# Routed experts rebuilt as a top-2 block dispatch: rows scattered to DRAM, expert chosen per block at run time, results gathered back

A Trainium2 kernel in Tile, reviewed for correctness before it was run.

## The reference

~~~python
import numpy as np
import jax
import jax.numpy as jnp
def _softmax(x, axis=-1):
    return jax.nn.softmax(x, axis=axis)
def _gelu(x):
    return jax.nn.gelu(x, approximate=True)
def _silu(x):
    return jax.nn.silu(x)
def _sigmoid(x):
    return jax.nn.sigmoid(x)
def _layernorm(x, axis=-1, eps=1e-05):
    m = jnp.mean(x, axis=axis, keepdims=True)
    v = jnp.var(x, axis=axis, keepdims=True)
    return (x - m) / jnp.sqrt(v + eps)
def _scatter_add(tgt, idx, src, axis=0):
    return tgt.at[idx].add(src)
def _segment_sum(src, seg, n):
    return jax.ops.segment_sum(src, seg, n)
kernel_name = 'mk_seq_postln_d1_jaxref_r4_e660eb'
def setup_inputs(seed: int=0):
    np.random.seed(seed)
    _w = jnp.asarray
    def _L0_attn_setup():
        import jax, jax.numpy as jnp
        import numpy as np
        import math
        EPS = 1e-05
        K = 4
        N = 16
        def _causal_depthwise_conv(x, w, b):
            c = x.shape[-1]
            y = jax.lax.conv_general_dilated(x, w, window_strides=(1,), padding=[(K - 1, 0)], dimension_numbers=('NWC', 'WIO', 'NWC'), feature_group_count=c)
            return y + b
        key = jax.random.key(seed)
        b, l, d = (1, 512, 256)
        di = 2 * d
        dt_rank = math.ceil(d / 16)
        ks = jax.random.split(key, 8)
        s = 0.02
        return {'x': jax.random.normal(ks[0], (b, l, d), jnp.float32), 'norm_scale': jnp.ones((d,), jnp.float32), 'w_in': jax.random.normal(ks[1], (d, 4 * d), jnp.float32) * s, 'conv_w': jax.random.normal(ks[2], (K, 1, di), jnp.float32) * 0.2, 'conv_b': jnp.zeros((di,), jnp.float32), 'A_log': jax.random.normal(ks[3], (di, N), jnp.float32) * 0.5, 'D': jax.random.normal(ks[4], (di,), jnp.float32) * 0.1, 'w_xproj': jax.random.normal(ks[5], (di, dt_rank + 2 * N), jnp.float32) * s, 'w_dt': jax.random.normal(ks[6], (dt_rank, di), jnp.float32) * s, 'b_dt': jnp.zeros((di,), jnp.float32), 'w_out': jax.random.normal(ks[7], (di, d), jnp.float32) * s}
    _L0_attn_in = _L0_attn_setup()
    def _L0_ffn_setup():
        import jax, jax.numpy as jnp
        import numpy as np
        D, H, O, E, TOPK = (256, 1024, 256, 8, 2)
        B, S = (4, 256)
        key = jax.random.key(seed)
        ks = jax.random.split(key, 12)
        std = 0.02
        return {'hidden_states': jax.random.normal(ks[0], (B, S, D), dtype=jnp.float32), 'norm_weight': jnp.ones((D,), dtype=jnp.float32), 'router_w': jax.random.normal(ks[1], (E, D), dtype=jnp.float32) * std, 'sw1': jax.random.normal(ks[2], (D, H), dtype=jnp.float32) * (1.0 / np.sqrt(D)), 'sb1': jnp.zeros((H,), dtype=jnp.float32), 'sw2': jax.random.normal(ks[3], (H, O), dtype=jnp.float32) * (1.0 / np.sqrt(H)), 'sb2': jnp.zeros((O,), dtype=jnp.float32), 'ew1': jax.random.normal(ks[4], (E, D, H), dtype=jnp.float32) * (1.0 / np.sqrt(D)), 'eb1': jnp.zeros((E, H), dtype=jnp.float32), 'ew2': jax.random.normal(ks[5], (E, H, O), dtype=jnp.float32) * (1.0 / np.sqrt(H)), 'eb2': jnp.zeros((E, O), dtype=jnp.float32)}
    _L0_ffn_in = _L0_ffn_setup()
    _d = {'L0_attn_x': _L0_attn_in['x'], 'L0_attn_norm_scale': _L0_attn_in['norm_scale'], 'L0_attn_w_in': _L0_attn_in['w_in'], 'L0_attn_conv_w': _L0_attn_in['conv_w'], 'L0_attn_conv_b': _L0_attn_in['conv_b'], 'L0_attn_A_log': _L0_attn_in['A_log'], 'L0_attn_D': _L0_attn_in['D'], 'L0_attn_w_xproj': _L0_attn_in['w_xproj'], 'L0_attn_w_dt': _L0_attn_in['w_dt'], 'L0_attn_b_dt': _L0_attn_in['b_dt'], 'L0_attn_w_out': _L0_attn_in['w_out'], 'L0_ffn_norm_weight': _L0_ffn_in['norm_weight'], 'L0_ffn_router_w': _L0_ffn_in['router_w'], 'L0_ffn_sw1': _L0_ffn_in['sw1'], 'L0_ffn_sb1': _L0_ffn_in['sb1'], 'L0_ffn_sw2': _L0_ffn_in['sw2'], 'L0_ffn_sb2': _L0_ffn_in['sb2'], 'L0_ffn_ew1': _L0_ffn_in['ew1'], 'L0_ffn_eb1': _L0_ffn_in['eb1'], 'L0_ffn_ew2': _L0_ffn_in['ew2'], 'L0_ffn_eb2': _L0_ffn_in['eb2']}
    _x0 = _d['L0_attn_x']
    _d['L0_attn_x'] = jax.random.normal(jax.random.fold_in(jax.random.key(seed), 1), (4, 1024, 256), dtype=_x0.dtype)
    del _x0
    return _d
def reference(L0_attn_x, L0_attn_norm_scale, L0_attn_w_in, L0_attn_conv_w, L0_attn_conv_b, L0_attn_A_log, L0_attn_D, L0_attn_w_xproj, L0_attn_w_dt, L0_attn_b_dt, L0_attn_w_out, L0_ffn_norm_weight, L0_ffn_router_w, L0_ffn_sw1, L0_ffn_sb1, L0_ffn_sw2, L0_ffn_sb2, L0_ffn_ew1, L0_ffn_eb1, L0_ffn_ew2, L0_ffn_eb2):
    def _L0_attn_ref(x, norm_scale, w_in, conv_w, conv_b, A_log, D, w_xproj, w_dt, b_dt, w_out):
        import jax, jax.numpy as jnp
        import numpy as np
        import math
        EPS = 1e-05
        K = 4
        N = 16
        def _causal_depthwise_conv(x, w, b):
            c = x.shape[-1]
            y = jax.lax.conv_general_dilated(x, w, window_strides=(1,), padding=[(K - 1, 0)], dimension_numbers=('NWC', 'WIO', 'NWC'), feature_group_count=c)
            return y + b
        dt_rank = w_dt.shape[0]
        h = x * jax.lax.rsqrt(jnp.mean(x * x, axis=-1, keepdims=True) + EPS) * norm_scale
        h = h @ w_in
        xs, res = jnp.split(h, 2, axis=-1)
        res = jax.nn.silu(res)
        xs = jax.nn.silu(_causal_depthwise_conv(xs, conv_w, conv_b))
        proj = xs @ w_xproj
        delta, B, C = jnp.split(proj, [dt_rank, dt_rank + N], axis=-1)
        delta = jax.nn.softplus(delta @ w_dt + b_dt)
        A = -jnp.exp(A_log)
        deltaA = jnp.exp(delta[..., None] * A)
        deltaBx = (delta * xs)[..., None] * B[:, :, None, :]
        def combine(e_i, e_j):
            a_i, b_i = e_i
            a_j, b_j = e_j
            return (a_i * a_j, a_j * b_i + b_j)
        _, ys = jax.lax.associative_scan(combine, (deltaA, deltaBx), axis=1)
        y = jnp.einsum('blcn,bln->blc', ys, C)
        out = (y + xs * D) * res
        return x + out @ w_out
    def _L0_ffn_ref(hidden_states, norm_weight, router_w, sw1, sb1, sw2, sb2, ew1, eb1, ew2, eb2):
        import jax, jax.numpy as jnp
        import numpy as np
        D, H, O, E, TOPK = (256, 1024, 256, 8, 2)
        B, S = (4, 256)
        b, s, d = hidden_states.shape
        var = jnp.mean(jnp.square(hidden_states), axis=-1, keepdims=True)
        normed = hidden_states * jax.lax.rsqrt(var + 1e-08) * norm_weight
        shared = jnp.maximum(normed @ sw1 + sb1, 0.0) @ sw2 + sb2
        flat = normed.reshape(-1, d)
        T = flat.shape[0]
        probs = jax.nn.sigmoid(flat @ router_w.T)
        scores, idx = jax.lax.top_k(probs, TOPK)
        w = scores / (jnp.sum(scores, axis=-1, keepdims=True) + 1e-06)
        comb = jnp.zeros((T, E), dtype=flat.dtype)
        comb = comb.at[jnp.arange(T)[:, None], idx].add(w)
        h = jnp.maximum(jnp.einsum('td,edh->teh', flat, ew1) + eb1[None, :, :], 0.0)
        eo = jnp.einsum('teh,eho->teo', h, ew2) + eb2[None, :, :]
        routed = jnp.einsum('teo,te->to', eo, comb)
        return shared + routed.reshape(b, s, -1)
    x = L0_attn_x
    x = _layernorm(x + _L0_attn_ref(x, L0_attn_norm_scale, L0_attn_w_in, L0_attn_conv_w, L0_attn_conv_b, L0_attn_A_log, L0_attn_D, L0_attn_w_xproj, L0_attn_w_dt, L0_attn_b_dt, L0_attn_w_out), axis=-1)
    x = _layernorm(x + _L0_ffn_ref(x, L0_ffn_norm_weight, L0_ffn_router_w, L0_ffn_sw1, L0_ffn_sb1, L0_ffn_sw2, L0_ffn_sb2, L0_ffn_ew1, L0_ffn_eb1, L0_ffn_ew2, L0_ffn_eb2), axis=-1)
    return x
_drawn_inputs = setup_inputs
def setup_inputs(seed=0):
    import zlib
    import numpy as np
    out = dict(_drawn_inputs(seed))
    spreads = {'L0_attn_norm_scale': (1.0, 0.6),
     'L0_attn_conv_b': (0.0, 0.8),
     'L0_attn_b_dt': (0.0, 0.8),
     'L0_ffn_norm_weight': (1.0, 0.2),
     'L0_ffn_sb1': (0.0, 0.1),
     'L0_ffn_sb2': (0.0, 0.1),
     'L0_ffn_eb1': (0.0, 0.1),
     'L0_ffn_eb2': (0.0, 0.1)}
    factors = {'L0_attn_w_in': 8.0,
     'L0_attn_conv_w': 8.0,
     'L0_attn_A_log': 8.0,
     'L0_attn_D': 8.0,
     'L0_attn_w_xproj': 8.0,
     'L0_attn_w_dt': 8.0,
     'L0_attn_w_out': 8.0}
    for name, (base, spread) in spreads.items():
        noise = np.random.default_rng([zlib.crc32(name.encode()), seed]).standard_normal(out[name].shape)
        drawn = base * np.exp(spread * noise) if base else spread * noise
        out[name] = jnp.asarray(drawn.astype(out[name].dtype))
    for name, factor in factors.items():
        out[name] = (out[name] * factor).astype(out[name].dtype)
    return out
~~~

## The kernel before

This version passed the check below.

~~~python
from contextlib import ExitStack
import concourse.bass as bass
import concourse.tile as tile
from concourse import mybir
from concourse.masks import make_identity
from concourse._compat import with_exitstack
F32 = mybir.dt.float32
AF = mybir.ActivationFunctionType
ALU = mybir.AluOpType
AX = mybir.AxisListType
P = 128
NSEQ, SEQ, D = 4, 1024, 256
DI = 2 * D
N = 16
R = 16
K = 4
H = 1024
E = 8
TOPK = 2
TC = 512
NCH = SEQ // TC
TT = TC // P
KD = D // P
KB = DI // P
HB = H // P
NPROJ = R + 2 * N
CW, CB, CD, CDT, CA = 0, K, K + 1, K + 2, K + 3
NCHAN = K + 3 + N
SHARED = E
@with_exitstack
def mamba_moe_kernel(
    ctx: ExitStack,
    tc: tile.TileContext,
    x: bass.AP,
    norms: bass.AP,
    w_in: bass.AP,
    chan: bass.AP,
    w_xproj: bass.AP,
    w_dt: bass.AP,
    w_out: bass.AP,
    router: bass.AP,
    b1: bass.AP,
    b2: bass.AP,
    sw1: bass.AP,
    sw2: bass.AP,
    ew1: bass.AP,
    ew2: bass.AP,
    out: bass.AP,
):
    nc = tc.nc
    const = ctx.enter_context(tc.tile_pool(name="const", bufs=1))
    small = ctx.enter_context(tc.tile_pool(name="small", bufs=3))
    one = ctx.enter_context(tc.tile_pool(name="one", bufs=1))
    two = ctx.enter_context(tc.tile_pool(name="two", bufs=2))
    hid = ctx.enter_context(tc.tile_pool(name="hid", bufs=HB + HB // 2))
    ps_mix = ctx.enter_context(tc.tile_pool(name="ps_mix", bufs=4, space=bass.MemoryType.PSUM))
    ps_up = ctx.enter_context(tc.tile_pool(name="ps_up", bufs=2, space=bass.MemoryType.PSUM))
    ps_dn = ctx.enter_context(tc.tile_pool(name="ps_dn", bufs=2, space=bass.MemoryType.PSUM))
    def load_x(b, c):
        t = two.tile([P, TT, D], F32, tag="x", name=f"x_{b}_{c}")
        nc.sync.dma_start(t, x[b, c * TC : (c + 1) * TC, :].rearrange("(t p) d -> p t d", p=P))
        return t
    first_x = load_x(0, 0)
    norms_sb = const.tile([P, 2, KD], F32, tag="norms", name="norms_sb")
    nc.sync.dma_start(norms_sb, norms)
    w_in_sb = const.tile([P, KD, 2 * DI], F32, tag="w_in", name="w_in_sb")
    nc.sync.dma_start(w_in_sb, w_in.rearrange("(k p) m -> p k m", p=P))
    chan_sb = const.tile([P, KB, NCHAN], F32, tag="chan", name="chan_sb")
    nc.sync.dma_start(chan_sb, chan.rearrange("(k p) m -> p k m", p=P))
    w_xp_sb = const.tile([P, KB, NPROJ], F32, tag="w_xp", name="w_xp_sb")
    nc.sync.dma_start(w_xp_sb, w_xproj.rearrange("(k p) m -> p k m", p=P))
    w_dt_sb = const.tile([R, DI], F32, tag="w_dt", name="w_dt_sb")
    nc.sync.dma_start(w_dt_sb, w_dt)
    w_out_sb = const.tile([P, KB, D], F32, tag="w_out", name="w_out_sb")
    nc.sync.dma_start(w_out_sb, w_out.rearrange("(k p) m -> p k m", p=P))
    router_sb = const.tile([P, KD, E], F32, tag="router", name="router_sb")
    nc.sync.dma_start(router_sb, router.rearrange("(k p) e -> p k e", p=P))
    b1_sb = const.tile([P, E + 1, HB], F32, tag="b1", name="b1_sb")
    nc.sync.dma_start(b1_sb, b1)
    b2_sb = const.tile([E + 1, D], F32, tag="b2", name="b2_sb")
    nc.sync.dma_start(b2_sb, b2)
    ident = const.tile([P, P], F32, tag="ident", name="ident")
    make_identity(nc, ident)
    before = const.tile([P, E, E], F32, tag="before", name="before")
    nc.gpsimd.memset(before, 1.0)
    nc.gpsimd.affine_select(
        out=before,
        in_=before,
        pattern=[[1, E], [-1, E]],
        compare_op=ALU.is_gt,
        fill=0.0,
        base=0,
        channel_multiplier=0,
    )
    a_sb = chan_sb[:, :, CA : CA + N]
    nc.scalar.activation(a_sb, a_sb, AF.Exp)
    nc.vector.tensor_scalar(a_sb, a_sb, -1.0, None, ALU.mult)
    state = const.tile([P, KB, N], F32, tag="state", name="state")
    halo = const.tile([P, KB, K - 1], F32, tag="halo", name="halo")
    def rsqrt(v, eps, name):
        ve = small.tile([P, TT], F32, tag="ve", name=f"ve_{name}")
        nc.vector.tensor_scalar(ve, v, eps, None, ALU.add)
        ln = small.tile([P, TT], F32, tag="ln", name=f"ln_{name}")
        nc.scalar.activation(ln, ve, AF.Ln)
        y = small.tile([P, TT], F32, tag="y0", name=f"y0_{name}")
        nc.scalar.activation(y, ln, AF.Exp, scale=-0.5)
        t = small.tile([P, TT], F32, tag="nt", name=f"nt_{name}")
        nc.vector.tensor_tensor(t, y, y, ALU.mult)
        nc.vector.tensor_tensor(t, t, ve, ALU.mult)
        nc.vector.tensor_scalar(t, t, -0.5, 1.5, ALU.mult, ALU.add)
        r = small.tile([P, TT], F32, tag="rstd", name=f"rstd_{name}")
        nc.vector.tensor_tensor(r, y, t, ALU.mult)
        return r
    def stats(src, name):
        mv = small.tile([P, TT, 2], F32, tag="mv", name=f"mv_{name}")
        for t in range(TT):
            st = small.tile([P, 6], F32, tag="bnst", name=f"bnst_{name}_{t}")
            nc.vector.bn_stats(st, src[:, t, :])
            nc.vector.bn_aggr(mv[:, t, :], st)
        return mv
    def rms_rstd(src, eps, name):
        mv = stats(src, name)
        ms = small.tile([P, TT], F32, tag="ms", name=f"ms_{name}")
        nc.vector.tensor_tensor(ms, mv[:, :, 0], mv[:, :, 0], ALU.mult)
        nc.vector.tensor_tensor(ms, ms, mv[:, :, 1], ALU.add)
        return rsqrt(ms, eps, name)
    def normed_T(src, rstd, which, dst, name):
        hn = one.tile([P, TT, D], F32, tag="hn", name=f"hn_{name}")
        for t in range(TT):
            nc.vector.tensor_scalar(hn[:, t, :], src[:, t, :], rstd[:, t : t + 1], None, ALU.mult)
        for k in range(KD):
            pt = ps_mix.tile([P, TC], F32, tag="mix", name=f"pt_{name}_{k}")
            for t in range(TT):
                nc.tensor.transpose(
                    pt[:, t * P : (t + 1) * P], hn[:, t, k * P : (k + 1) * P], ident
                )
            nc.scalar.activation(
                dst[:, k, :], pt, AF.Identity, scale=norms_sb[:, which, k : k + 1]
            )
    def layernorm(src, dst, name):
        mv = stats(src, name)
        rstd = rsqrt(mv[:, :, 1], 1e-5, name)
        for t in range(TT):
            nc.vector.tensor_scalar(
                dst[:, t, :], src[:, t, :], mv[:, t, 0:1], rstd[:, t : t + 1],
                ALU.subtract, ALU.mult,
            )
    def mixer(b, xs_in, made):
        acc = two.tile([P, NCH * TT, D], F32, tag="acc", name=f"acc_{b}")
        x1T = two.tile([P, KD, SEQ], F32, tag="x1T", name=f"x1T_{b}")
        comb = two.tile([P, NCH * TT, E + 1], F32, tag="comb", name=f"comb_{b}")
        combT = one.tile([E + 1, SEQ], F32, tag="combT", name=f"combT_{b}")
        made[b] = (acc, x1T, comb, combT)
        nc.gpsimd.memset(comb[:, :, E : E + 1], 1.0)
        for c in range(NCH):
            s = f"{b}_{c}"
            x_sb = xs_in.pop((b, c))
            nxt = (b, c + 1) if c + 1 < NCH else (b + 1, 0)
            if nxt[0] < NSEQ:
                xs_in[nxt] = load_x(*nxt)
            rstd = rms_rstd(x_sb, 1e-5, f"r1_{s}")
            hT = one.tile([P, KD, TC], F32, tag="hT", name=f"hT_{s}")
            normed_T(x_sb, rstd, 0, hT, f"n1_{s}")
            yield
            xpad = one.tile([P, KB, K - 1 + TC], F32, tag="xpad", name=f"xpad_{s}")
            res = one.tile([P, KB, TC], F32, tag="res", name=f"res_{s}")
            if c == 0:
                nc.gpsimd.memset(xpad[:, :, 0 : K - 1], 0.0)
            else:
                nc.gpsimd.tensor_copy(xpad[:, :, 0 : K - 1], halo)
            for m in range(2 * KB):
                pi = ps_mix.tile([P, TC], F32, tag="mix", name=f"pi_{s}_{m}")
                for k in range(KD):
                    nc.tensor.matmul(
                        pi, lhsT=w_in_sb[:, k, m * P : (m + 1) * P], rhs=hT[:, k, :],
                        start=(k == 0), stop=(k == KD - 1),
                    )
                if m < KB:
                    nc.scalar.copy(xpad[:, m, K - 1 :], pi)
                else:
                    sg = two.tile([P, TC], F32, tag="sg", name=f"sg_{s}_{m}")
                    nc.scalar.activation(sg, pi, AF.Sigmoid)
                    nc.vector.tensor_tensor(res[:, m - KB, :], pi, sg, ALU.mult)
                yield
            if c + 1 < NCH:
                nc.gpsimd.tensor_copy(halo, xpad[:, :, TC:])
            xs = one.tile([P, KB, TC], F32, tag="xs", name=f"xs_{s}")
            for k in range(KB):
                xk = xs[:, k, :]
                nc.vector.tensor_scalar(
                    xk, xpad[:, k, 0:TC], chan_sb[:, k, CW : CW + 1], chan_sb[:, k, CB : CB + 1],
                    ALU.mult, ALU.add,
                )
                for j in range(1, K):
                    nc.vector.scalar_tensor_tensor(
                        xk, xpad[:, k, j : j + TC], chan_sb[:, k, CW + j : CW + j + 1], xk,
                        ALU.mult, ALU.add,
                    )
                sg = two.tile([P, TC], F32, tag="sg", name=f"sgc_{s}_{k}")
                nc.scalar.activation(sg, xk, AF.Sigmoid)
                nc.vector.tensor_tensor(xk, xk, sg, ALU.mult)
                yield
            pp = ps_mix.tile([NPROJ, TC], F32, tag="mix", name=f"pp_{s}")
            for k in range(KB):
                nc.tensor.matmul(
                    pp, lhsT=w_xp_sb[:, k, :], rhs=xs[:, k, :], start=(k == 0), stop=(k == KB - 1)
                )
            proj = one.tile([NPROJ, TC], F32, tag="proj", name=f"proj_{s}")
            nc.scalar.copy(proj, pp)
            delta = one.tile([P, KB, TC], F32, tag="delta", name=f"delta_{s}")
            y = one.tile([P, KB, TC], F32, tag="y", name=f"y_{s}")
            for k in range(KB):
                pz = ps_mix.tile([P, TC], F32, tag="mix", name=f"pz_{s}_{k}")
                nc.tensor.matmul(
                    pz, lhsT=w_dt_sb[:, k * P : (k + 1) * P], rhs=proj[0:R, :], start=True, stop=True
                )
                bdt = chan_sb[:, k, CDT : CDT + 1]
                dk = delta[:, k, :]
                za = two.tile([P, TC], F32, tag="sp_e", name=f"za_{s}_{k}")
                nc.scalar.activation(za, pz, AF.Abs, bias=bdt)
                nc.vector.tensor_scalar(dk, pz, bdt, 0.0, ALU.add, ALU.max)
                nc.scalar.activation(za, za, AF.Exp, scale=-1.0)
                u = two.tile([P, TC], F32, tag="sp_u", name=f"u_{s}_{k}")
                nc.vector.tensor_scalar(u, za, 1.0, None, ALU.add)
                lu = two.tile([P, TC], F32, tag="sg", name=f"lu_{s}_{k}")
                nc.scalar.activation(lu, u, AF.Ln)
                nc.vector.scalar_tensor_tensor(u, u, 1.0, za, ALU.subtract, ALU.subtract)
                nc.gpsimd.tensor_tensor(lu, lu, u, ALU.subtract)
                nc.gpsimd.tensor_tensor(dk, dk, lu, ALU.add)
                nc.vector.tensor_scalar(
                    y[:, k, :], xs[:, k, :], chan_sb[:, k, CD : CD + 1], None, ALU.mult
                )
                nc.gpsimd.tensor_tensor(xs[:, k, :], xs[:, k, :], dk, ALU.mult)
                yield
            for n in range(N):
                bc = []
                for row in (R + n, R + N + n):
                    pb = ps_mix.tile([P, TC], F32, tag="mix", name=f"pb_{s}_{row}")
                    nc.tensor.matmul(
                        pb, lhsT=ident[0:NPROJ, row : row + 1].to_broadcast([NPROJ, P]), rhs=proj,
                        start=True, stop=True,
                    )
                    bc.append(pb)
                for k in range(KB):
                    da = two.tile([P, TC], F32, tag="da", name=f"da_{s}_{n}_{k}")
                    nc.scalar.activation(
                        da, delta[:, k, :], AF.Exp, scale=chan_sb[:, k, CA + n : CA + n + 1]
                    )
                    db = two.tile([P, TC], F32, tag="db", name=f"db_{s}_{n}_{k}")
                    nc.vector.tensor_tensor(db, xs[:, k, :], bc[0], ALU.mult)
                    hs = two.tile([P, TC], F32, tag="hs", name=f"hs_{s}_{n}_{k}")
                    st = state[:, k, n : n + 1]
                    nc.vector.tensor_tensor_scan(
                        hs, da, db, 0.0 if c == 0 else st, ALU.mult, ALU.add
                    )
                    if c + 1 < NCH:
                        nc.gpsimd.tensor_copy(st, hs[:, TC - 1 : TC])
                    hc = two.tile([P, TC], F32, tag="hc", name=f"hc_{s}_{n}_{k}")
                    nc.vector.tensor_tensor(hc, hs, bc[1], ALU.mult)
                    nc.gpsimd.tensor_tensor(y[:, k, :], y[:, k, :], hc, ALU.add)
                    yield
            for k in range(KB):
                nc.gpsimd.tensor_tensor(y[:, k, :], y[:, k, :], res[:, k, :], ALU.mult)
            summed = one.tile([P, TT, D], F32, tag="summed", name=f"summed_{s}")
            for t in range(TT):
                po = ps_mix.tile([P, D], F32, tag="mix", name=f"po_{s}_{t}")
                for k in range(KB):
                    nc.tensor.matmul(
                        po, lhsT=y[:, k, t * P : (t + 1) * P], rhs=w_out_sb[:, k, :],
                        start=(k == 0), stop=(k == KB - 1),
                    )
                nc.vector.scalar_tensor_tensor(
                    summed[:, t, :], x_sb[:, t, :], 2.0, po, ALU.mult, ALU.add
                )
                yield
            tiles = slice(c * TT, (c + 1) * TT)
            x1 = acc[:, tiles, :]
            layernorm(summed, x1, f"l1_{s}")
            yield
            rstd = rms_rstd(x1, 1e-8, f"r2_{s}")
            normed_T(x1, rstd, 1, x1T[:, :, c * TC : (c + 1) * TC], f"n2_{s}")
            yield
            pr = ps_mix.tile([P, TT, E], F32, tag="mix", name=f"pr_{s}")
            for t in range(TT):
                for k in range(KD):
                    nc.tensor.matmul(
                        pr[:, t, :],
                        lhsT=x1T[:, k, c * TC + t * P : c * TC + (t + 1) * P],
                        rhs=router_sb[:, k, :],
                        start=(k == 0), stop=(k == KD - 1),
                    )
            probs = small.tile([P, TT, E], F32, tag="probs", name=f"probs_{s}")
            nc.scalar.activation(probs, pr, AF.Sigmoid)
            full = [P, TT, E, E]
            other = probs.unsqueeze(2).to_broadcast(full)
            own = probs.unsqueeze(3).to_broadcast(full)
            ahead = one.tile(full, F32, tag="ahead", name=f"ahead_{s}")
            tie = one.tile(full, F32, tag="tie", name=f"tie_{s}")
            nc.vector.tensor_tensor(ahead, other, own, ALU.is_gt)
            nc.vector.tensor_tensor(tie, other, own, ALU.is_equal)
            nc.vector.tensor_tensor(tie, tie, before.unsqueeze(1).to_broadcast(full), ALU.mult)
            nc.vector.tensor_tensor(ahead, ahead, tie, ALU.add)
            rank = small.tile([P, TT, E], F32, tag="rank", name=f"rank_{s}")
            nc.vector.tensor_reduce(rank, ahead, AX.X, ALU.add)
            nc.vector.scalar_tensor_tensor(
                rank, rank, float(TOPK), probs, ALU.is_lt, ALU.mult
            )
            den = small.tile([P, TT], F32, tag="den", name=f"den_{s}")
            nc.vector.tensor_reduce(den, rank, AX.X, ALU.add)
            nc.vector.tensor_scalar(den, den, 1e-6, None, ALU.add)
            rden = small.tile([P, TT], F32, tag="rden", name=f"rden_{s}")
            nc.vector.reciprocal(rden, den)
            nc.vector.tensor_tensor(
                comb[:, tiles, 0:E], rank, rden.unsqueeze(2).to_broadcast([P, TT, E]), ALU.mult
            )
            pc = ps_mix.tile([E + 1, TC], F32, tag="mix", name=f"pc_{s}")
            for t in range(TT):
                nc.tensor.transpose(
                    pc[:, t * P : (t + 1) * P], comb[:, c * TT + t, :], ident
                )
            nc.scalar.copy(combT[:, c * TC : (c + 1) * TC], pc)
            yield
    def load_expert(b, e):
        w1 = two.tile([P, KD, H], F32, tag="w1", name=f"w1_{b}_{e}")
        w2 = two.tile([P, HB, D], F32, tag="w2", name=f"w2_{b}_{e}")
        nc.sync.dma_start(w1, (sw1 if e == SHARED else ew1[e]).rearrange("(k p) h -> p k h", p=P))
        nc.sync.dma_start(w2, (sw2 if e == SHARED else ew2[e]).rearrange("(k p) o -> p k o", p=P))
        return w1, w2
    order = [SHARED, *range(E)]
    def experts(b, made):
        acc, x1T, comb, combT = made.pop(b)
        units = [(e, c) for e in order for c in range(NCH)]
        weights = {}
        def up(e, c, some, hidden):
            w1 = weights[e][0]
            for m in some:
                pu = ps_up.tile([P, TC], F32, tag="up", name=f"pu_{b}_{e}_{c}_{m}")
                for k in range(KD):
                    nc.tensor.matmul(
                        pu, lhsT=w1[:, k, m * P : (m + 1) * P], rhs=x1T[:, k, c * TC : (c + 1) * TC],
                        start=(k == 0), stop=(k == KD - 1),
                    )
                h = hid.tile([P, TC], F32, tag="h", name=f"h_{b}_{e}_{c}_{m}")
                nc.scalar.activation(h, pu, AF.Relu, bias=b1_sb[:, e, m : m + 1])
                hidden.append(h)
                yield
        def down(e, c, hidden):
            w2 = weights[e][1]
            for t in range(TT):
                tok = c * TT + t
                pd = ps_dn.tile([P, D], F32, tag="dn", name=f"pd_{b}_{e}_{tok}")
                for m in range(HB):
                    nc.tensor.matmul(
                        pd, lhsT=hidden[m][:, t * P : (t + 1) * P], rhs=w2[:, m, :],
                        start=(m == 0), stop=(m == HB - 1 and e != SHARED),
                    )
                if e == SHARED:
                    nc.tensor.matmul(
                        pd, lhsT=combT[:, tok * P : (tok + 1) * P], rhs=b2_sb, start=False, stop=True
                    )
                    nc.vector.tensor_tensor(acc[:, tok, :], acc[:, tok, :], pd, ALU.add)
                else:
                    nc.vector.scalar_tensor_tensor(
                        acc[:, tok, :], pd, comb[:, tok, e : e + 1], acc[:, tok, :],
                        ALU.mult, ALU.add,
                    )
                yield
        half = HB // 2
        weights[order[0]] = load_expert(b, order[0])
        hidden = []
        yield from up(*units[0], range(half), hidden)
        for i, (e, c) in enumerate(units):
            if c == 0 and e != order[-1]:
                nxt = order[order.index(e) + 1]
                weights[nxt] = load_expert(b, nxt)
            yield from up(e, c, range(half, HB), hidden)
            ahead = []
            if i + 1 < len(units):
                yield from up(*units[i + 1], range(half), ahead)
            yield from down(e, c, hidden)
            hidden = ahead
        for c in range(NCH):
            o = acc[:, c * TT : (c + 1) * TT, :]
            layernorm(o, o, f"l2_{b}_{c}")
            nc.sync.dma_start(
                out[b, c * TC : (c + 1) * TC, :].rearrange("(t p) d -> p t d", p=P), o
            )
            yield
    xs_in, made = {(0, 0): first_x}, {}
    n_mixer = sum(1 for _ in mixer(0, xs_in, made))
    n_experts = len(order) * NCH * (HB + TT) + NCH
    for b in range(NSEQ):
        side = mixer(b + 1, xs_in, made) if b + 1 < NSEQ else iter(())
        due = 0.0
        for _ in experts(b, made):
            due += n_mixer / (n_experts - 2 * NCH)
            while due >= 1.0:
                due -= 1.0
                next(side, None)
        for _ in side:
            pass
def kernel(**inputs):
    import numpy as np
    import concourse.bacc as bacc
    from concourse.bass_utils import run_bass_kernel_spmd as run
    a = {k: np.asarray(v) for k, v in inputs.items()}
    m = {k[len("L0_attn_") :]: v for k, v in a.items() if k.startswith("L0_attn_")}
    f = {k[len("L0_ffn_") :]: v for k, v in a.items() if k.startswith("L0_ffn_")}
    def column(v):
        return v.reshape(-1, 1)
    arrays = {
        "x": m["x"],
        "norms": np.stack([m["norm_scale"], f["norm_weight"]]).reshape(2, KD, P).transpose(2, 0, 1),
        "w_in": m["w_in"],
        "chan": np.concatenate(
            [
                m["conv_w"].reshape(K, DI).T,
                column(m["conv_b"]),
                column(m["D"]),
                column(m["b_dt"]),
                m["A_log"],
            ],
            axis=1,
        ),
        "w_xproj": m["w_xproj"],
        "w_dt": m["w_dt"],
        "w_out": m["w_out"],
        "router": f["router_w"].T,
        "b1": np.concatenate([f["eb1"], f["sb1"].reshape(1, H)]).reshape(E + 1, HB, P).transpose(2, 0, 1),
        "b2": np.concatenate([f["eb2"], f["sb2"].reshape(1, D)]),
        "sw1": f["sw1"],
        "sw2": f["sw2"],
        "ew1": f["ew1"],
        "ew2": f["ew2"],
    }
    arrays = {f"in_{k}": np.ascontiguousarray(v) for k, v in arrays.items()}
    nc = bacc.Bacc("TRN2", target_bir_lowering=False, num_devices=1)
    args = [
        nc.dram_tensor(k, v.shape, mybir.dt.from_np(v.dtype), kind="ExternalInput").ap()
        for k, v in arrays.items()
    ]
    out = nc.dram_tensor("out", (NSEQ, SEQ, D), F32, kind="ExternalOutput").ap()
    with tile.TileContext(nc) as tc:
        mamba_moe_kernel(tc, *args, out)
    r = run(nc, [arrays], core_ids=[0])
    return r.results[0]["out"]
~~~

## The change

The dense version runs all eight experts over every token. This version places each token's two choices into 256-row blocks that each belong to one expert, and runs only the 15 blocks that the worst split of 2048 choices can need. Ranks and block offsets come from prefix counts on the tensor engine. Normalised rows are scattered to a DRAM buffer, each block's weights are fetched by an expert index read at run time, and block results are gathered back and combined with the routing weights. The shared expert stays dense, and the next sequence's mixer still runs interleaved with the experts.

~~~diff
--- before.py
+++ after.py
@@ -26,8 +26,14 @@
 NPROJ = R + 2 * N
 CW, CB, CD, CDT, CA = 0, K, K + 1, K + 2, K + 3
 NCHAN = K + 3 + N
 SHARED = E
+BS = 256
+BT = BS // P
+NB = SEQ * TOPK // BS + E - 1
+NS = NB * BS
+ST = NCH * TT
+I32, U32 = mybir.dt.int32, mybir.dt.uint32
 @with_exitstack
 def mamba_moe_kernel(
     ctx: ExitStack,
     tc: tile.TileContext,
@@ -52,8 +58,9 @@
     small = ctx.enter_context(tc.tile_pool(name="small", bufs=3))
     one = ctx.enter_context(tc.tile_pool(name="one", bufs=1))
     two = ctx.enter_context(tc.tile_pool(name="two", bufs=2))
     hid = ctx.enter_context(tc.tile_pool(name="hid", bufs=HB + HB // 2))
+    dram = ctx.enter_context(tc.tile_pool(name="dram", bufs=2, space=bass.MemoryType.DRAM))
     ps_mix = ctx.enter_context(tc.tile_pool(name="ps_mix", bufs=4, space=bass.MemoryType.PSUM))
     ps_up = ctx.enter_context(tc.tile_pool(name="ps_up", bufs=2, space=bass.MemoryType.PSUM))
     ps_dn = ctx.enter_context(tc.tile_pool(name="ps_dn", bufs=2, space=bass.MemoryType.PSUM))
     def load_x(b, c):
@@ -74,10 +81,8 @@
     w_out_sb = const.tile([P, KB, D], F32, tag="w_out", name="w_out_sb")
     nc.sync.dma_start(w_out_sb, w_out.rearrange("(k p) m -> p k m", p=P))
     router_sb = const.tile([P, KD, E], F32, tag="router", name="router_sb")
     nc.sync.dma_start(router_sb, router.rearrange("(k p) e -> p k e", p=P))
-    b1_sb = const.tile([P, E + 1, HB], F32, tag="b1", name="b1_sb")
-    nc.sync.dma_start(b1_sb, b1)
     b2_sb = const.tile([E + 1, D], F32, tag="b2", name="b2_sb")
     nc.sync.dma_start(b2_sb, b2)
     ident = const.tile([P, P], F32, tag="ident", name="ident")
     make_identity(nc, ident)
@@ -91,8 +96,22 @@
         fill=0.0,
         base=0,
         channel_multiplier=0,
     )
+    upper = const.tile([P, P], F32, tag="upper", name="upper")
+    ones = const.tile([P, P], F32, tag="ones", name="ones")
+    nc.gpsimd.memset(ones, 1.0)
+    nc.gpsimd.memset(upper, 1.0)
+    nc.gpsimd.affine_select(
+        out=upper, in_=upper, pattern=[[1, P]], compare_op=ALU.is_gt, fill=0.0, base=0,
+        channel_multiplier=-1,
+    )
+    steps_i = const.tile([P, NB], I32, tag="steps_i", name="steps_i")
+    nc.gpsimd.iota(steps_i, pattern=[[1, NB]], base=0, channel_multiplier=0)
+    steps = const.tile([P, NB], F32, tag="steps", name="steps")
+    nc.vector.tensor_copy(steps, steps_i)
+    thresholds = const.tile([P, SEQ // BS], F32, tag="thresholds", name="thresholds")
+    nc.vector.tensor_scalar(thresholds, steps[:, 0 : SEQ // BS], float(BS), None, ALU.mult)
     a_sb = chan_sb[:, :, CA : CA + N]
     nc.scalar.activation(a_sb, a_sb, AF.Exp)
     nc.vector.tensor_scalar(a_sb, a_sb, -1.0, None, ALU.mult)
     state = const.tile([P, KB, N], F32, tag="state", name="state")
@@ -123,10 +142,11 @@
         ms = small.tile([P, TT], F32, tag="ms", name=f"ms_{name}")
         nc.vector.tensor_tensor(ms, mv[:, :, 0], mv[:, :, 0], ALU.mult)
         nc.vector.tensor_tensor(ms, ms, mv[:, :, 1], ALU.add)
         return rsqrt(ms, eps, name)
-    def normed_T(src, rstd, which, dst, name):
-        hn = one.tile([P, TT, D], F32, tag="hn", name=f"hn_{name}")
+    def normed_T(src, rstd, which, dst, name, hn=None):
+        if hn is None:
+            hn = one.tile([P, TT, D], F32, tag="hn", name=f"hn_{name}")
         for t in range(TT):
             nc.vector.tensor_scalar(hn[:, t, :], src[:, t, :], rstd[:, t : t + 1], None, ALU.mult)
         for k in range(KD):
             pt = ps_mix.tile([P, TC], F32, tag="mix", name=f"pt_{name}_{k}")
@@ -146,12 +166,14 @@
                 ALU.subtract, ALU.mult,
             )
     def mixer(b, xs_in, made):
         acc = two.tile([P, NCH * TT, D], F32, tag="acc", name=f"acc_{b}")
-        x1T = two.tile([P, KD, SEQ], F32, tag="x1T", name=f"x1T_{b}")
+        x1T = one.tile([P, KD, SEQ], F32, tag="x1T", name=f"x1T_{b}")
         comb = two.tile([P, NCH * TT, E + 1], F32, tag="comb", name=f"comb_{b}")
         combT = one.tile([E + 1, SEQ], F32, tag="combT", name=f"combT_{b}")
-        made[b] = (acc, x1T, comb, combT)
+        rank = one.tile([P, ST, E], F32, tag="rank", name=f"rank_{b}")
+        normed = one.tile([P, ST, D], F32, tag="normed", name=f"normed_{b}")
+        rows = dram.tile([NS, D], F32, tag="rows", name=f"rows_{b}")
         nc.gpsimd.memset(comb[:, :, E : E + 1], 1.0)
         for c in range(NCH):
             s = f"{b}_{c}"
             x_sb = xs_in.pop((b, c))
@@ -277,9 +299,11 @@
             x1 = acc[:, tiles, :]
             layernorm(summed, x1, f"l1_{s}")
             yield
             rstd = rms_rstd(x1, 1e-8, f"r2_{s}")
-            normed_T(x1, rstd, 1, x1T[:, :, c * TC : (c + 1) * TC], f"n2_{s}")
+            normed_T(
+                x1, rstd, 1, x1T[:, :, c * TC : (c + 1) * TC], f"n2_{s}", normed[:, tiles, :]
+            )
             yield
             pr = ps_mix.tile([P, TT, E], F32, tag="mix", name=f"pr_{s}")
             for t in range(TT):
                 for k in range(KD):
@@ -299,102 +323,228 @@
             nc.vector.tensor_tensor(ahead, other, own, ALU.is_gt)
             nc.vector.tensor_tensor(tie, other, own, ALU.is_equal)
             nc.vector.tensor_tensor(tie, tie, before.unsqueeze(1).to_broadcast(full), ALU.mult)
             nc.vector.tensor_tensor(ahead, ahead, tie, ALU.add)
-            rank = small.tile([P, TT, E], F32, tag="rank", name=f"rank_{s}")
-            nc.vector.tensor_reduce(rank, ahead, AX.X, ALU.add)
+            place = rank[:, tiles, :]
+            nc.vector.tensor_reduce(place, ahead, AX.X, ALU.add)
+            taken = small.tile([P, TT, E], F32, tag="taken", name=f"taken_{s}")
             nc.vector.scalar_tensor_tensor(
-                rank, rank, float(TOPK), probs, ALU.is_lt, ALU.mult
+                taken, place, float(TOPK), probs, ALU.is_lt, ALU.mult
             )
             den = small.tile([P, TT], F32, tag="den", name=f"den_{s}")
-            nc.vector.tensor_reduce(den, rank, AX.X, ALU.add)
+            nc.vector.tensor_reduce(den, taken, AX.X, ALU.add)
             nc.vector.tensor_scalar(den, den, 1e-6, None, ALU.add)
             rden = small.tile([P, TT], F32, tag="rden", name=f"rden_{s}")
             nc.vector.reciprocal(rden, den)
             nc.vector.tensor_tensor(
-                comb[:, tiles, 0:E], rank, rden.unsqueeze(2).to_broadcast([P, TT, E]), ALU.mult
+                comb[:, tiles, 0:E], taken, rden.unsqueeze(2).to_broadcast([P, TT, E]), ALU.mult
             )
             pc = ps_mix.tile([E + 1, TC], F32, tag="mix", name=f"pc_{s}")
             for t in range(TT):
                 nc.tensor.transpose(
                     pc[:, t * P : (t + 1) * P], comb[:, c * TT + t, :], ident
                 )
             nc.scalar.copy(combT[:, c * TC : (c + 1) * TC], pc)
             yield
-    def load_expert(b, e):
-        w1 = two.tile([P, KD, H], F32, tag="w1", name=f"w1_{b}_{e}")
-        w2 = two.tile([P, HB, D], F32, tag="w2", name=f"w2_{b}_{e}")
-        nc.sync.dma_start(w1, (sw1 if e == SHARED else ew1[e]).rearrange("(k p) h -> p k h", p=P))
-        nc.sync.dma_start(w2, (sw2 if e == SHARED else ew2[e]).rearrange("(k p) o -> p k o", p=P))
-        return w1, w2
-    order = [SHARED, *range(E)]
+        full = [P, ST, E]
+        both = one.tile(full, F32, tag="both", name=f"both_{b}")
+        nc.vector.tensor_scalar(both, rank, float(TOPK), None, ALU.is_lt)
+        first = one.tile(full, F32, tag="first", name=f"first_{b}")
+        nc.vector.tensor_scalar(first, rank, 1.0, None, ALU.is_lt)
+        second = one.tile(full, F32, tag="second", name=f"second_{b}")
+        nc.vector.tensor_tensor(second, both, first, ALU.subtract)
+        sofar = one.tile([P, ST + 1, E], F32, tag="sofar", name=f"sofar_{b}")
+        nc.gpsimd.memset(sofar[:, 0, :], 0.0)
+        for t in range(ST):
+            nc.gpsimd.tensor_tensor(sofar[:, t + 1, :], sofar[:, t, :], both[:, t, :], ALU.add)
+        pq = ps_mix.tile([P, ST + 1, E], F32, tag="mix", name=f"pq_{b}")
+        nc.tensor.matmul(pq, lhsT=ones, rhs=sofar, start=True, stop=False)
+        nc.tensor.matmul(pq[:, 0:ST, :], lhsT=upper, rhs=both, start=False, stop=True)
+        counts = one.tile([P, E], F32, tag="counts", name=f"counts_{b}")
+        nc.vector.tensor_copy(counts, pq[:, ST, :])
+        steps4 = [P, E, SEQ // BS]
+        over = one.tile(steps4, F32, tag="over", name=f"over_{b}")
+        nc.vector.tensor_tensor(
+            over, counts.unsqueeze(2).to_broadcast(steps4),
+            thresholds.unsqueeze(1).to_broadcast(steps4), ALU.is_gt,
+        )
+        blocks = one.tile([P, E], F32, tag="blocks", name=f"blocks_{b}")
+        nc.vector.tensor_reduce(blocks, over, AX.X, ALU.add)
+        ee = one.tile([P, E, E], F32, tag="ee", name=f"ee_{b}")
+        nc.vector.tensor_tensor(ee, before, blocks.unsqueeze(1).to_broadcast([P, E, E]), ALU.mult)
+        base = one.tile([P, E], F32, tag="base", name=f"base_{b}")
+        nc.vector.tensor_reduce(base, ee, AX.X, ALU.add)
+        ends = one.tile([P, E], F32, tag="ends", name=f"ends_{b}")
+        nc.vector.tensor_tensor(ends, base, blocks, ALU.add)
+        eb = [P, NB, E - 1]
+        past = one.tile(eb, F32, tag="past", name=f"past_{b}")
+        nc.vector.tensor_tensor(
+            past, steps.unsqueeze(2).to_broadcast(eb),
+            ends[:, 0 : E - 1].unsqueeze(1).to_broadcast(eb), ALU.is_ge,
+        )
+        whose_f = one.tile([P, NB], F32, tag="whose_f", name=f"whose_f_{b}")
+        nc.vector.tensor_reduce(whose_f, past, AX.X, ALU.add)
+        whose = two.tile([P, NB], I32, tag="whose", name=f"whose_{b}")
+        nc.vector.tensor_copy(whose, whose_f)
+        row = one.tile(full, F32, tag="row", name=f"row_{b}")
+        nc.vector.scalar_tensor_tensor(
+            row, base.unsqueeze(1).to_broadcast(full), float(BS), pq[:, 0:ST, :], ALU.mult, ALU.add
+        )
+        at, weight = [], []
+        for i, mask in enumerate((first, second)):
+            m = one.tile(full, F32, tag="m_row", name=f"m_row_{b}_{i}")
+            nc.vector.tensor_tensor(m, mask, row, ALU.mult)
+            r = one.tile([P, ST], F32, tag="r_f", name=f"r_f_{b}_{i}")
+            nc.vector.tensor_reduce(r, m, AX.X, ALU.add)
+            ri = two.tile([P, ST], I32, tag=f"at{i}", name=f"at{i}_{b}")
+            nc.vector.tensor_copy(ri, r)
+            at.append(ri)
+            m = one.tile(full, F32, tag="m_row", name=f"m_w_{b}_{i}")
+            nc.vector.tensor_tensor(m, mask, comb[:, :, 0:E], ALU.mult)
+            w = two.tile([P, ST], F32, tag=f"weight{i}", name=f"weight{i}_{b}")
+            nc.vector.tensor_reduce(w, m, AX.X, ALU.add)
+            weight.append(w)
+        yield
+        scatters = []
+        for t in range(ST):
+            for ri in at:
+                ins = nc.gpsimd.indirect_dma_start(
+                    rows[:, :], bass.IndirectOffsetOnAxis(ri[:, t : t + 1].bitcast(U32), 0),
+                    normed[:, t, :], None,
+                ).ins
+                for other in scatters:
+                    tc.declare_no_dep(ins, other, reason="no two choices share a row")
+                scatters.append(ins)
+            yield
+        made[b] = (acc, x1T, comb, combT, rows, scatters, whose, at, weight)
+    def load_weights(w1_of, w2_of, b1_of, name):
+        w1 = two.tile([P, KD, H], F32, tag="w1", name=f"w1_{name}")
+        w2 = two.tile([P, HB, D], F32, tag="w2", name=f"w2_{name}")
+        wb = two.tile([P, HB], F32, tag="wb", name=f"wb_{name}")
+        nc.sync.dma_start(w1, w1_of.rearrange("(k p) h -> p k h", p=P))
+        nc.sync.dma_start(wb, b1_of)
+        nc.sync.dma_start(w2, w2_of.rearrange("(k p) o -> p k o", p=P))
+        return w1, w2, wb
     def experts(b, made):
-        acc, x1T, comb, combT = made.pop(b)
-        units = [(e, c) for e in order for c in range(NCH)]
-        weights = {}
-        def up(e, c, some, hidden):
-            w1 = weights[e][0]
+        acc, x1T, comb, combT, rows, scatters, whose, at, weight = made.pop(b)
+        results = dram.tile([NS, D], F32, tag="results", name=f"results_{b}")
+        units = [(SHARED, c) for c in range(NCH)] + [(None, j) for j in range(NB)]
+        def weights_of(u):
+            e, j = units[u]
+            if e is not None:
+                return load_weights(sw1, sw2, b1[:, SHARED, :], f"{b}_s") if j == 0 else None
+            who = nc.sync.value_load(whose[0:1, j : j + 1], min_val=0, max_val=E - 1)
+            one_of = bass.ds(who, 1)
+            return load_weights(
+                ew1[one_of].rearrange("e d h -> (e d) h"),
+                ew2[one_of].rearrange("e h o -> (e h) o"),
+                b1[:, one_of, :].rearrange("p e k -> p (e k)"),
+                f"{b}_{j}",
+            )
+        def rows_of(u):
+            e, j = units[u]
+            if e is not None:
+                return x1T[:, :, j * TC : (j + 1) * TC]
+            xb = two.tile([P, BT, D], F32, tag="xb", name=f"xb_{b}_{j}")
+            ins = nc.sync.dma_start(
+                xb, rows[j * BS : (j + 1) * BS, :].rearrange("(t p) d -> p t d", p=P)
+            ).ins
+            for scatter in scatters:
+                tc.add_manual_dep(
+                    ins, scatter.name,
+                    mybir.DependencyInfo(mybir.DependencyClass.Sync, mybir.DependencyReason.DATA),
+                    reason="rows of any scatter",
+                )
+            xT = two.tile([P, KD, BS], F32, tag="xT", name=f"xT_{b}_{j}")
+            pt = ps_up.tile([P, KD, BS], F32, tag="up", name=f"pbt_{b}_{j}")
+            for k in range(KD):
+                for t in range(BT):
+                    nc.tensor.transpose(
+                        pt[:, k, t * P : (t + 1) * P], xb[:, t, k * P : (k + 1) * P], ident
+                    )
+            for k in range(KD):
+                nc.scalar.activation(
+                    xT[:, k, :], pt[:, k, :], AF.Identity, scale=norms_sb[:, 1, k : k + 1]
+                )
+            return xT
+        def up(u, w, xT, some, hidden):
+            size = xT.shape[-1]
             for m in some:
-                pu = ps_up.tile([P, TC], F32, tag="up", name=f"pu_{b}_{e}_{c}_{m}")
+                pu = ps_up.tile([P, size], F32, tag="up", name=f"pu_{b}_{u}_{m}")
                 for k in range(KD):
                     nc.tensor.matmul(
-                        pu, lhsT=w1[:, k, m * P : (m + 1) * P], rhs=x1T[:, k, c * TC : (c + 1) * TC],
+                        pu, lhsT=w[0][:, k, m * P : (m + 1) * P], rhs=xT[:, k, :],
                         start=(k == 0), stop=(k == KD - 1),
                     )
-                h = hid.tile([P, TC], F32, tag="h", name=f"h_{b}_{e}_{c}_{m}")
-                nc.scalar.activation(h, pu, AF.Relu, bias=b1_sb[:, e, m : m + 1])
+                h = hid.tile([P, size], F32, tag="h", name=f"h_{b}_{u}_{m}")
+                nc.scalar.activation(h, pu, AF.Relu, bias=w[2][:, m : m + 1])
                 hidden.append(h)
                 yield
-        def down(e, c, hidden):
-            w2 = weights[e][1]
-            for t in range(TT):
-                tok = c * TT + t
-                pd = ps_dn.tile([P, D], F32, tag="dn", name=f"pd_{b}_{e}_{tok}")
+        def down(u, w, hidden):
+            e, j = units[u]
+            if e is None:
+                rb = two.tile([P, BT, D], F32, tag="rb", name=f"rb_{b}_{j}")
+            for t in range(TT if e is not None else BT):
+                pd = ps_dn.tile([P, D], F32, tag="dn", name=f"pd_{b}_{u}_{t}")
                 for m in range(HB):
                     nc.tensor.matmul(
-                        pd, lhsT=hidden[m][:, t * P : (t + 1) * P], rhs=w2[:, m, :],
-                        start=(m == 0), stop=(m == HB - 1 and e != SHARED),
-                    )
-                if e == SHARED:
+                        pd, lhsT=hidden[m][:, t * P : (t + 1) * P],
+                        rhs=w[1][:, m, :],
+                        start=(m == 0), stop=(m == HB - 1 and e is None),
+                    )
+                if e is not None:
+                    tok = j * TT + t
                     nc.tensor.matmul(
                         pd, lhsT=combT[:, tok * P : (tok + 1) * P], rhs=b2_sb, start=False, stop=True
                     )
                     nc.vector.tensor_tensor(acc[:, tok, :], acc[:, tok, :], pd, ALU.add)
                 else:
+                    nc.scalar.copy(rb[:, t, :], pd)
+                yield
+            if e is None:
+                nc.sync.dma_start(
+                    results[j * BS : (j + 1) * BS, :].rearrange("(t p) d -> p t d", p=P), rb
+                )
+        half = HB // 2
+        w, xT = weights_of(0), rows_of(0)
+        hidden = []
+        yield from up(0, w, xT, range(half), hidden)
+        for u in range(len(units)):
+            if u + 1 < len(units):
+                w_next = weights_of(u + 1) or w
+            yield from up(u, w, xT, range(half, HB), hidden)
+            ahead = []
+            if u + 1 < len(units):
+                xT = rows_of(u + 1)
+                yield from up(u + 1, w_next, xT, range(half), ahead)
+            yield from down(u, w, hidden)
+            hidden, w = ahead, w_next
+        for c in range(NCH):
+            for t in range(c * TT, (c + 1) * TT):
+                for i in range(TOPK):
+                    got = two.tile([P, D], F32, tag=f"got{i}", name=f"got{i}_{b}_{t}")
+                    nc.gpsimd.indirect_dma_start(
+                        got, None, results[:, :],
+                        bass.IndirectOffsetOnAxis(at[i][:, t : t + 1].bitcast(U32), 0),
+                    )
                     nc.vector.scalar_tensor_tensor(
-                        acc[:, tok, :], pd, comb[:, tok, e : e + 1], acc[:, tok, :],
-                        ALU.mult, ALU.add,
-                    )
-                yield
-        half = HB // 2
-        weights[order[0]] = load_expert(b, order[0])
-        hidden = []
-        yield from up(*units[0], range(half), hidden)
-        for i, (e, c) in enumerate(units):
-            if c == 0 and e != order[-1]:
-                nxt = order[order.index(e) + 1]
-                weights[nxt] = load_expert(b, nxt)
-            yield from up(e, c, range(half, HB), hidden)
-            ahead = []
-            if i + 1 < len(units):
-                yield from up(*units[i + 1], range(half), ahead)
-            yield from down(e, c, hidden)
-            hidden = ahead
-        for c in range(NCH):
+                        acc[:, t, :], got, weight[i][:, t : t + 1], acc[:, t, :], ALU.mult, ALU.add
+                    )
+                yield
             o = acc[:, c * TT : (c + 1) * TT, :]
             layernorm(o, o, f"l2_{b}_{c}")
             nc.sync.dma_start(
                 out[b, c * TC : (c + 1) * TC, :].rearrange("(t p) d -> p t d", p=P), o
             )
             yield
     xs_in, made = {(0, 0): first_x}, {}
     n_mixer = sum(1 for _ in mixer(0, xs_in, made))
-    n_experts = len(order) * NCH * (HB + TT) + NCH
+    n_experts = NCH * (HB + TT) + NB * (HB + BT) + ST + NCH
     for b in range(NSEQ):
         side = mixer(b + 1, xs_in, made) if b + 1 < NSEQ else iter(())
         due = 0.0
         for _ in experts(b, made):
-            due += n_mixer / (n_experts - 2 * NCH)
+            due += n_mixer / (n_experts - ST - 2 * NCH)
             while due >= 1.0:
                 due -= 1.0
                 next(side, None)
         for _ in side:
~~~

## The check

The check is the build for the chip, then a run in the instruction-level simulator with its race detector on. The run must end, and the outputs must be finite and agree with the reference within bounds. The ways it can end:

A. it passes
B. a data race: two accesses to the same memory (SBUF, PSUM or DRAM) that nothing orders, a PSUM bank conflict among them
C. a semaphore race: a wait that different increments can meet, or an increment or clear that is not ordered with a wait and can change what the wait sees
D. deadlock or hang: instructions wait on each other for ever, whether the build finds the cycle, the simulator stops, or the run times out
E. NaN or inf turns up in an output or on the way
F. wrong values: finite, but they differ from the reference by more than the check allows
G. a read of memory that was never written or still holds another tile's data, or an access out of bounds
H. the build refuses the kernel: no space, an operand or instruction that the hardware rules do not allow, or a check of the builder such as low-precision accumulation
I. the chip stops the program with an error

## The review, before the run

**SBUF space (least trusted).** All pools are open together, and each tag costs its largest tile times `bufs`. Bytes per partition, rounded to 32:

- `const`: 18,880. `b1_sb` is gone; `upper`, `ones`, `steps_i`, `steps` and `thresholds` are new.
- `small`: 576 × 3 = 1,728.
- `one`: 61,504 of old tiles, plus `x1T` 8,192, `normed` 8,192 and about 2,880 of routing tiles, giving 80,768.
- `two`: 51,712 × 2 = 103,424. `x1T` left; `xb`, `xT` and `rb` (2,048 each), `got0` and `got1` (1,024 each) and some small tags arrived.
- `hid`: 12 × 2,048 = 24,576.

The sum is 229,376 bytes, which is 224 KiB. The same count for the old version gives 208,768 bytes, about 203.9 KiB.

The Trainium skill's page "SBUF — State Buffer" gives 224 KiB active per partition, but about 208 KiB (212,992) usable after the DMA-descriptor scratch. The old version fits with roughly 4 KiB spare. The new one is about 16 KiB over. Moving `x1T` to `one` returns 8 KiB, and `normed` alone spends that again. The build should refuse the pools before anything is simulated.

**Padding rows (second suspicion).** `rows` has NS = 15 × 256 = 3,840 rows. Per sequence, 1024 × 2 = 2,048 distinct rows are scattered, so 1,792 are never written. Every block is loaded whole by `rows[j * BS : (j + 1) * BS, :]`, and nothing clears the buffer.

If the build fits, the loads into `xb` read NaN fill, which, unless a check stops it there, goes on to the transposes, `pu`, `h` and `rb`. With a pass-through transpose the NaN stays in padding columns, and the gathers never fetch those rows. With an identity product, 0 × NaN would spread over the 128-row tile. A finiteness check on the way would stop the run either way.

**Scatter ordering.** The sixteen scatters are declared independent. Their rows are disjoint: base × 256 plus an exclusive rank per expert. Each block load takes a `Sync` dependency on every scatter. A race detector that takes `rows[:, :]` as the whole footprint could still object.

**Checked and found sound:**

- Prefix counts: `upper[p, i]` is 1 for i > p. `ones` times `sofar` adds earlier tiles, and slot ST holds the totals. The values are small integers, exact in fp32.
- PSUM `pq`: the first matmul starts over 72 columns and the second accumulates on 64 of them. Column group ST gets no `stop`, which on the chip changes nothing.
- Blocks: the sum of ceil(count/256) is at most 15. `whose` lies in 0..7 because only seven ends are compared.
- PSUM banks: 4 + 2 + 2 = 8. `pbt` is [128, 2, 256] fp32, exactly one bank.
- Single-buffered `x1T` and `combT`: the shared units read them in about the first 28 expert yields. The next mixer first writes them near mixer yield 87, so no slot cycle appears.
- `whose`, `at0`, `at1`, `weight0` and `weight1` have two slots, enough for one sequence of overlap.
- `hid`: at most 8 + 4 tiles live, matching 12 slots.
- `results`: all 15 blocks are written, and the gathers read the tile after those writes.
- Numerics: relu, second layer, then weight matches the reference; `b2_sb` still adds the routed biases through `combT`.

**Smaller doubts.** Sixty `value_load` calls feed three dynamic DMAs each on the sync engine, so register lifetime depends on scheduling. The dynamic slice `b1[:, one_of, :]` followed by a rearrange must be accepted by the builder.

Chances: A 11%, B 6%, C 1%, D 2%, E 18%, F 2%, G 8%, H 51%, I 1%.

Forecast: H

## The result

The version was refused by the build.

~~~text
ValueError: Not enough space for pool "hid" with 24 kb per partition, max_allocated=0 in MemoryType.SB. There was 7.84375 kb per partition left
  Pool allocated at kernel.py:61
  line 594, in kernel: mamba_moe_kernel(tc, *args, out)
~~~

## The repair

A later version passed the same check. Against the failing version:

~~~diff
--- before.py
+++ after.py
@@ -55,7 +55,7 @@
 ):
     nc = tc.nc
     const = ctx.enter_context(tc.tile_pool(name="const", bufs=1))
-    small = ctx.enter_context(tc.tile_pool(name="small", bufs=3))
+    small = ctx.enter_context(tc.tile_pool(name="small", bufs=2))
     one = ctx.enter_context(tc.tile_pool(name="one", bufs=1))
     two = ctx.enter_context(tc.tile_pool(name="two", bufs=2))
     hid = ctx.enter_context(tc.tile_pool(name="hid", bufs=HB + HB // 2))
@@ -116,6 +116,15 @@
     nc.vector.tensor_scalar(a_sb, a_sb, -1.0, None, ALU.mult)
     state = const.tile([P, KB, N], F32, tag="state", name="state")
     halo = const.tile([P, KB, K - 1], F32, tag="halo", name="halo")
+    zeros = one.tile([P, D], F32, tag="rowset", name="zeros")
+    nc.gpsimd.memset(zeros, 0.0)
+    rows_of_turn = []
+    for i in range(2):
+        t = dram.tile([NS, D], F32, tag=f"rows{i}", name=f"rows{i}", bufs=1)
+        nc.sync.dma_start(
+            t.rearrange("(p n) d -> p n d", p=P), zeros.unsqueeze(1).to_broadcast([P, NS // P, D])
+        )
+        rows_of_turn.append(t)
     def rsqrt(v, eps, name):
         ve = small.tile([P, TT], F32, tag="ve", name=f"ve_{name}")
         nc.vector.tensor_scalar(ve, v, eps, None, ALU.add)
@@ -145,7 +154,7 @@
         return rsqrt(ms, eps, name)
     def normed_T(src, rstd, which, dst, name, hn=None):
         if hn is None:
-            hn = one.tile([P, TT, D], F32, tag="hn", name=f"hn_{name}")
+            hn = one.tile([P, TT, D], F32, tag="rowset", name=f"hn_{name}")
         for t in range(TT):
             nc.vector.tensor_scalar(hn[:, t, :], src[:, t, :], rstd[:, t : t + 1], None, ALU.mult)
         for k in range(KD):
@@ -172,7 +181,7 @@
         combT = one.tile([E + 1, SEQ], F32, tag="combT", name=f"combT_{b}")
         rank = one.tile([P, ST, E], F32, tag="rank", name=f"rank_{b}")
         normed = one.tile([P, ST, D], F32, tag="normed", name=f"normed_{b}")
-        rows = dram.tile([NS, D], F32, tag="rows", name=f"rows_{b}")
+        rows = rows_of_turn[b % 2]
         nc.gpsimd.memset(comb[:, :, E : E + 1], 1.0)
         for c in range(NCH):
             s = f"{b}_{c}"
@@ -283,7 +292,7 @@
                     yield
             for k in range(KB):
                 nc.gpsimd.tensor_tensor(y[:, k, :], y[:, k, :], res[:, k, :], ALU.mult)
-            summed = one.tile([P, TT, D], F32, tag="summed", name=f"summed_{s}")
+            summed = one.tile([P, TT, D], F32, tag="rowset", name=f"summed_{s}")
             for t in range(TT):
                 po = ps_mix.tile([P, D], F32, tag="mix", name=f"po_{s}_{t}")
                 for k in range(KB):
@@ -427,7 +436,7 @@
     def experts(b, made):
         acc, x1T, comb, combT, rows, scatters, whose, at, weight = made.pop(b)
         results = dram.tile([NS, D], F32, tag="results", name=f"results_{b}")
-        units = [(SHARED, c) for c in range(NCH)] + [(None, j) for j in range(NB)]
+        units = [(SHARED, c) for c in range(SEQ // BS)] + [(None, j) for j in range(NB)]
         def weights_of(u):
             e, j = units[u]
             if e is not None:
@@ -443,7 +452,7 @@
         def rows_of(u):
             e, j = units[u]
             if e is not None:
-                return x1T[:, :, j * TC : (j + 1) * TC]
+                return x1T[:, :, j * BS : (j + 1) * BS]
             xb = two.tile([P, BT, D], F32, tag="xb", name=f"xb_{b}_{j}")
             ins = nc.sync.dma_start(
                 xb, rows[j * BS : (j + 1) * BS, :].rearrange("(t p) d -> p t d", p=P)
@@ -467,15 +476,14 @@
                 )
             return xT
         def up(u, w, xT, some, hidden):
-            size = xT.shape[-1]
             for m in some:
-                pu = ps_up.tile([P, size], F32, tag="up", name=f"pu_{b}_{u}_{m}")
+                pu = ps_up.tile([P, BS], F32, tag="up", name=f"pu_{b}_{u}_{m}")
                 for k in range(KD):
                     nc.tensor.matmul(
                         pu, lhsT=w[0][:, k, m * P : (m + 1) * P], rhs=xT[:, k, :],
                         start=(k == 0), stop=(k == KD - 1),
                     )
-                h = hid.tile([P, size], F32, tag="h", name=f"h_{b}_{u}_{m}")
+                h = hid.tile([P, BS], F32, tag="h", name=f"h_{b}_{u}_{m}")
                 nc.scalar.activation(h, pu, AF.Relu, bias=w[2][:, m : m + 1])
                 hidden.append(h)
                 yield
@@ -483,7 +491,7 @@
             e, j = units[u]
             if e is None:
                 rb = two.tile([P, BT, D], F32, tag="rb", name=f"rb_{b}_{j}")
-            for t in range(TT if e is not None else BT):
+            for t in range(BT):
                 pd = ps_dn.tile([P, D], F32, tag="dn", name=f"pd_{b}_{u}_{t}")
                 for m in range(HB):
                     nc.tensor.matmul(
@@ -492,7 +500,7 @@
                         start=(m == 0), stop=(m == HB - 1 and e is None),
                     )
                 if e is not None:
-                    tok = j * TT + t
+                    tok = j * BT + t
                     nc.tensor.matmul(
                         pd, lhsT=combT[:, tok * P : (tok + 1) * P], rhs=b2_sb, start=False, stop=True
                     )
@@ -538,7 +546,7 @@
             yield
     xs_in, made = {(0, 0): first_x}, {}
     n_mixer = sum(1 for _ in mixer(0, xs_in, made))
-    n_experts = NCH * (HB + TT) + NB * (HB + BT) + ST + NCH
+    n_experts = (SEQ // BS + NB) * (HB + BT) + ST + NCH
     for b in range(NSEQ):
         side = mixer(b + 1, xs_in, made) if b + 1 < NSEQ else iter(())
         due = 0.0
~~~

## Which parts matter

Each of these was run through the same check:

- only the part of the repair at lines 286 to 430 (from `summed = one.tile([P, TT, D], F32, tag="summed", name=f"summed_{s}")`) of the failing version: was refused by the build ("IndexError: slice (Some(1024), Some(1536), None) for dimension 2 is out of range [0, 1024] for [128, 2, 1024] /   line 594, in kernel: mamba_moe_kernel(tc, *args, out) /   line 545, in mamba_moe_kernel: for _ in experts(b, made):")
- only the part of the repair at lines 478 to 486 (from `h = hid.tile([P, size], F32, tag="h", name=f"h_{b}_{u}_{m}")`) of the failing version: was refused by the build ("AssertionError: activation free size mismatch: AP[0] has 256 elements per partition, AP[1] has 512 elements per partition /   line 594, in kernel: mamba_moe_kernel(tc, *args, out) /   line 545, in mamba_moe_kernel: for _ in experts(b, made):")
- the repair without its part at lines 446 to 472 (from `return x1T[:, :, j * TC : (j + 1) * TC]`) of the failing version: was refused by the build ("AssertionError: activation free size mismatch: AP[0] has 256 elements per partition, AP[1] has 512 elements per partition /   line 603, in kernel: mamba_moe_kernel(tc, *args, out) /   line 554, in mamba_moe_kernel: for _ in experts(b, made):")
- the repair without its part at lines 495 to 541 (from `tok = j * TT + t`) of the failing version: was refused by the build ("IndexError: slice (Some(1024), Some(1152), None) for dimension 1 is out of range [0, 1024] for [9, 1024] /   line 602, in kernel: mamba_moe_kernel(tc, *args, out) /   line 553, in mamba_moe_kernel: for _ in experts(b, made):")
- only the part of the repair at lines 58 to 119 (from `small = ctx.enter_context(tc.tile_pool(name="small", bufs=3))`) of the failing version: was refused by the build, as before
- only the part of the repair at lines 495 to 541 (from `tok = j * TT + t`) of the failing version: was refused by the build, as before

## Why

**The fault is the SBUF budget.** The pools `const`, `small`, `one`, `two` and `hid` are all open together. Each tag costs its largest tile times `bufs`. Counted per partition and rounded up to 32 bytes, the failing version needs:

- `const`: 18,880
- `small`: 576 × 3 = 1,728
- `one`: 80,768
- `two`: 51,712 × 2 = 103,424
- `hid`: 12 × 2,048 = 24,576

The first four add up to 204,800 bytes. The tool reports 7.84375 kb left for `hid`, which is 8,032 bytes, and `hid` asks for 24. The shortage is 24,576 − 8,032 = 16,544 bytes.

Those figures put the usable space at 212,832 bytes. That is 160 below 208 KiB, and what holds the 160 is not shown. The old version counts to 208,768, so it had about 4 KiB spare.

**What grew.** The total rose by 20,608 bytes.

- `one` rose by 19,264: `x1T` moved in at 8,192, `normed = one.tile([P, ST, D], ...)` added 8,192, and the routing tiles added 2,880.
- `two` rose by only 448. It gave up two copies of `x1T`, but took `xb`, `xT`, `rb`, `got0`, `got1` and small tags, each twice.
- `const` rose by 896 net.

`hid` itself did not change. It is named because the four pools opened before it leave too little room for it.

**When the check speaks.** Two partial versions, still over budget by this count, stopped instead with an IndexError and an activation size mismatch raised from `for _ in experts(b, made):`. The space error therefore does not come before the trace has reached that loop, and those two runs say nothing about space.

**What the repair frees.**

- `h = hid.tile([P, BS], ...)` halves each hidden tile: 12 × 1,024 = 12,288 bytes.
- `hn` and `summed` now share the tag "rowset": 4,096 bytes.
- `small` with `bufs=2`: 576 bytes.

Together this is 16,960 against a shortage of 16,544, leaving about 416 bytes. By this count all three are needed; without the `small` line the kernel would still be 160 bytes over. None was left out alone in a run. This is a cure: the footprint really falls below the limit.

**Lines that make the narrower `hid` tile legal.** The shared expert must then run in 256-token units: `(SHARED, c) for c in range(SEQ // BS)`, `x1T[:, :, j * BS : (j + 1) * BS]`, `for t in range(BT)` and `tok = j * BT + t`. They free nothing themselves, but the runs show they belong together:

- With the `hid` part alone, or without the part at 446 to 472, a 256-element and a 512-element operand meet.
- With the part at 286 to 430 alone (the new unit list and the `summed` tag), the `x1T` slice runs to 1536 of 1024.
- Without the `tok` part, the `combT` slice runs to 1152 of 1024.

The `tok` part alone was refused as before.

**Lines unrelated to the refusal.** `rows_of_turn` and the `zeros` fill concern DRAM. They zero both buffers once, before any scatter, so the 3,840 − 2,048 = 1,792 rows that a sequence does not scatter hold zeros or, from the third sequence on, possibly rows of the sequence two before. `zeros` costs no extra SBUF, since it shares "rowset". The part at 58 to 119, which holds these and the `small` line, was refused as before when run alone. The new `pu` width lies in PSUM. The `n_experts` line only paces the interleave.

**Not settled.** No run has the space fault repaired and the unwritten rows left in place, so whether they would have failed the check is open (not run).

## On a chip

The build refuses the kernel, so nothing reaches a chip. The Trainium skill's page "SBUF — State Buffer" gives 224 KiB active per partition and about 208 KiB after the DMA-descriptor scratch; the pools count to 224 KiB, so this is a real limit, and forcing the layout would put tiles on the scratch that the `nc.gpsimd.indirect_dma_start` descriptors use (inferred from that page and the code, not run).

## The review in hindsight

The forecast was right, and the step that decided it was adding up every tag per pool: "The sum is 229,376 bytes, which is 224 KiB", set against about 212,992 usable. The tool's figures confirm it. The review's first four pools add up to 204,800, which leaves 8,192, and the build reported 8,032. Counting the old version by the same method, at 208,768, checked the method against a version known to fit.

It also saw why the saving was lost: "Moving `x1T` to `one` returns 8 KiB, and `normed` alone spends that again."

One real flaw is the weight given to that result. A shortage of 16 KiB, from a count that reproduced the old version's fit, still got only 51%. Another 18% went to NaN from padding rows, which could only matter once the build had succeeded. The padding concern itself is sound as reading: the repair zeroes both row buffers once at the start, though no run isolates it.

## What to carry to other kernels

When a change adds tiles to a kernel whose SBUF is nearly full, add up every tag in every open SBUF pool, largest tile times `bufs`, and compare with about 208 KiB per partition on trn2; count the version known to fit first, to learn the spare room. The pool in the message is the one that found no room and may not have changed at all, so look for growth in the others too. When a tile is narrowed to save space, change every loop bound and index that assumed the old width together: four of the partial versions here failed with size mismatches or slices out of range.
